# A change to a kernel

A Trainium2 kernel in raw Bass. Each change is traced through the code before it is run; then its result is given, and at the end why.

## The inputs

The reference program's inputs, by name, type and shape:

~~~text
x: float32 [64, 32, 512]
itok_B_0_15: int32 [64]
itok_Bx16_0_63: int32 [64, 16]
itok_B_207_1644: int32 [64]
itok_B_0_7: int32 [64]
L0_cond_weights: float32 [16, 32, 32]
L0_ffn_qweight: int32 [64, 512]
L0_ffn_qzeros: int32 [4, 64]
L0_ffn_scales: float16 [4, 512]
L0_ffn_bias: float16 [512]
L1_cond_Wq: float32 [4096, 512]
L1_cond_Wk: float32 [1024, 512]
L1_cond_Wv: float32 [1024, 512]
L1_cond_Wo: float32 [512, 4096]
L1_cond_q_norm_w: float32 [128]
L1_cond_k_norm_w: float32 [128]
L1_cond_k_cache: float32 [64, 32, 8, 128]
L1_cond_v_cache: float32 [64, 32, 8, 128]
L1_ffn_W_up: float32 [512, 512]
L1_ffn_gate_w: float32 [4, 512]
L1_ffn_expert_bias: float32 [4]
L1_ffn_lora_A: float32 [4, 8, 512]
L1_ffn_lora_B: float32 [4, 512, 8]
L2_cond_W: float32 [512, 512]
L2_cond_lora_A: float32 [16, 512, 16]
L2_cond_lora_B: float32 [16, 16, 512]
L2_ffn_w1q: float32 [1376, 128]
L2_ffn_a1: float32 [2, 512]
L2_ffn_b1: float32 [1376, 2]
L2_ffn_w3q: float32 [1376, 128]
L2_ffn_a3: float32 [2, 512]
L2_ffn_b3: float32 [1376, 2]
L2_ffn_w2q: float32 [512, 344]
L2_ffn_a2: float32 [2, 1376]
L2_ffn_b2: float32 [512, 2]
L3_cond_W: float32 [512, 512]
L3_cond_Wr: float32 [8, 512]
L3_cond_A: float32 [8, 16, 512]
L3_cond_B: float32 [8, 512, 16]
L3_ffn_qweight_t: int8 [512, 512]
L3_ffn_wscale: float32 [512]
L3_ffn_bias: float32 [512]
~~~

## The kernel

This version passes the check below. Parts that the changes do not touch are left out, as marked.

~~~python
from contextlib import ExitStack
import numpy as np
import concourse.bass as bass
from concourse import mybir
F32 = mybir.dt.float32
BF16 = mybir.dt.bfloat16
F16 = mybir.dt.float16
I32 = mybir.dt.int32
U32 = mybir.dt.uint32
ALU = mybir.AluOpType
ACT = mybir.ActivationFunctionType
AX = mybir.AxisListType
P = 128
B, S, HID = 64, 32, 512
KC = HID // P
GB = P // S
GROUPS = B // GB
D = 128
# ... lines 19 to 59 left out
        self.projected, self.raw_copied, self.squared, self.summed = (sem(n) for n in ("projected", "raw_copied", "squared", "summed"))
# ... lines 61 to 64 left out
        self.passed = sem("passed")
        self.dma_k = [sem(f"dma_k{i}") for i in range(2)]
        self.dma_v = [sem(f"dma_v{i}") for i in range(2)]
ROPE_PARTS = [[(0, 12, 0)], [(12, HQH - 12, 0), (HQH, HKH, 2)]]
# ... lines 69 to 72 left out
def rotate(e, W, r, i, gathers=None):
# ... lines 74 to 77 left out
    done, powers = STEPS * r + STEPS1 * i, RSTEPS * r + 6 * i
    for t0, t1 in ((0, 1), (1, 2), (2, 3)) if i == 0 else ((3, NQT),):
# ... lines 80 to 89 left out
        done = done + 1
# ... lines 91 to 97 left out
    done = done + len(ROPE_PARTS[i])
    for half, (to, of) in enumerate(((0, H2), (H2, 0))):
# ... lines 100 to 106 left out
        done = done + len(ROPE_PARTS[i])
        e.wait_ge(rope_step, done)
        e.tensor_tensor(rot[:, h0:h1, to:to + H2], rot[:, h0:h1, to:to + H2], tmp[:, 0:n, :], ALU.add).then_inc(rope_step, 1)
        done = done + 1
    e.wait_ge(rope_step, done)
def attention(nc, sb, pb, sem, wqkv, wo, o_last, dma_wqkv, dma_wo, x1T_d, tab_d, y_d, A, ident, iota, seqf, v_rows, load_beside, W):
    k_sb, v_sb, bt, v_row, xT, tab = W.k_sb, W.v_sb, W.bt, W.v_row, W.xT, W.tab
    raw, v_raw, ss, rot, passed = W.raw, W.v_raw, W.ss, W.rot, W.passed
    csn, qkT, q_copied, placed = W.csn, W.qkT, W.q_copied, W.placed
    dma_k, dma_v, rows_ready, q_turned = W.dma_k, W.dma_v, W.rows_ready, W.q_turned
    projected, raw_copied, squared, summed, rstd_step, rope_step = W.projected, W.raw_copied, W.squared, W.summed, W.rstd_step, W.rope_step
# ... lines 118 to 172 left out
    first = lambda r: is_(r, 0)
# ... lines 174 to 177 left out
    with nc.Block() as block:
        @block.sync
        def _(e):
            def load_new(r, a):
                wait(e, weighed, UNITS * (r - 1) + HKH * (a + 1))
                e.wait_ge(raw_copied, NT * (r + 1))
                for h in range(HKH):
                    at = slice(h * D, h * D + D)
# ... lines 186 to 221 left out
        def _(e):
            def load_w(half):
                for t in range(NT):
                    at = slice(512 * t, 512 * t + 512)
# ... lines 226 to 243 left out
            def body(r, xg=None, weights=False):
                if last(r):
                    load_v(r, 2)
                    load_v(r, 3)
                    return
                rotate(e, W, r + 1, 0, lambda: load_v(r, 2))
                rotate(e, W, r + 1, 1)
                load_v(r, 3)
                e.wait_ge(raw_copied, NT * (r + 2))
                if xg is not None:
                    load_x(xg, (GROUPS // 2, GROUPS // 2), r + 2)
                if weights:
                    load_w(1)
                load_rows(r + 1)
                load_v(r + 1, 0)
                load_v(r + 1, 1)
# ... lines 260 to 278 left out
        def _(e):
# ... lines 280 to 331 left out
            def weigh(r, u):
# ... lines 333 to 367 left out
        def _(e):
# ... lines 369 to 380 left out
            def exp(r, u):
                n = UNITS * r + u
                e.wait_ge(masked, n + 1)
                e.activation(scores(u), scores(u), ACT.Exp, bias=nmax[:, u % 2:u % 2 + 1], scale=-1.0,
                             accum_out=rsum[:, u % 2:u % 2 + 1]).then_inc(exped, 1)
# ... lines 386 to 431 left out
        def _(e):
# ... lines 433 to 474 left out
            def turn(r, m):
                b, j = divmod(m, TURNS)
                rows, at = slice(S * b, S * b + S), slice(S * j, S * j + S)
# ... lines 478 to 521 left out
def embed(nc, sb, pb, sem, wqkv, wo, dma_wqkv, A, x1T_d, tab_d, ident, iota, dma_const, seqf, v_rows, W):
# ... lines 523 to 587 left out
    with nc.Block() as block:
        @block.sync
        def _(e):
# ... lines 591 to 601 left out
            for g in range(GROUPS):
# ... lines 603 to 605 left out
                if g in WEIGHTS_AT:
                    for t in WEIGHTS_AT[g]:
                        at = slice(512 * t, 512 * t + 512)
# ... lines 609 to 731 left out
        def _(e):
# ... lines 733 to 793 left out
            e.activation(W.k_sb[:, 0, NPP, :, :], W.qkT[:, 0, HQH:HT, :], ACT.Copy).then_inc(W.placed, 1)
            e.activation(warm[:, :], offs[:, :], ACT.Exp)
        @block.vector
        def _(e):
            done = [0]
            def step(ins):
                done[0] += 1
                ins.then_inc(chain_v, 1)
                e.wait_ge(chain_v, done[0])
            def spread(part):
                g0, g1 = MIX_PARTS[part]
                e.wait_ge(dma_mix[part], 16 * (g1 - g0))
                for b in range(GB):
                    at = slice(S * b, S * b + S)
                    e.tensor_copy(bd[at, g0:g1, at], packed[at, g0:g1, :]).then_inc(bd_ready, 1)
            e.wait_ge(dma_c, 32)
            e.tensor_scalar(row[:, :], cond[:, :], float(COND_C), offs[:, 0:1], ALU.mult, ALU.add).then_inc(row_ready, 1)
# ... lines 811 to 828 left out
            e.tensor_tensor(wd[:], diff, sc, ALU.mult).then_inc(deq, 1)
# ... lines 830 to 833 left out
            e.tensor_scalar(minus_sine, minus_sine, -1.0, None, ALU.mult).then_inc(minus, 1)
            for g in range(GROUPS):
# ... lines 836 to 839 left out
                e.tensor_tensor(s16[:, i, :], f16[:, i, :], bias[:], ALU.add).then_inc(sum_ready, 1)
                e.wait_ge(sum_ready, g + 1)
                wait(e, x1_turned, g - 2)
                e.tensor_tensor(x1[:, g % 3, :], xa[:, g % XB, :], s16[:, i, :], ALU.add).then_inc(x1_ready, 1)
# ... lines 844 to 849 left out
                if g in PROJECT_AT and PROJECT_AT[g] < NQT:
                    t = PROJECT_AT[g]
                    e.wait_ge(W.squared, t + 1)
                    e.tensor_reduce(W.ss[:, 4 * t:4 * t + 4], ps_p[bank_of(t)][:, :].rearrange("p (h d) -> p h d", h=4), AX.X, ALU.add).then_inc(W.summed, 1)
                if g in SUMS_AT:
                    to, of = SUMS_AT[g]
                    e.wait_ge(dma_fold, 16 * 5)
                    e.tensor_reduce(fold[to][:, :, 0:P], fold[of].rearrange("p k (j n) -> p k n j", j=KC), AX.X, ALU.add).then_inc(folded_v, 1)
E1, R1 = 4, 8
R2 = 16
HF = 1376
HC = HF // 4
LR = 2
E3, R3 = 8, 16
SPLITS = 3
TR0 = GB * R2
UX = HC + LR
UCH = [(0, P), (P, P), (2 * P, UX - 2 * P)]
BF = mybir.dt.bfloat16
I8 = mybir.dt.int8
QMAX = 127.0
I_STEPS = GROUPS // 2
# ... lines 872 to 874 left out
def inside(region, names):
    flat, views, at = region[:, :, :].rearrange("p k n -> p (k n)"), {}, 0
# ... lines 877 to 882 left out
def tail(nc, sb, pb, sem, there, wo, o_last, dma_beside, A, x1T_d, y_d, out_d, ident):
    w = {}
    loads = []
    after = inside(wo, AFTER)
# ... lines 887 to 901 left out
    iota8 = weight("iota8", [P, E3])
# ... lines 903 to 905 left out
    w1q = weight("w1q", [P, HF])
    w3q = weight("w3q", [P, HF])
    b1x = weight("b1x", [P, HF])
    b3x = weight("b3x", [P, HF])
    a2 = weight("a2", [P, LR, HF])
    w2x = weight("w2x", [P, len(UCH), HID])
    w3 = weight("w3", [P, KC, HID])
    wra = weight("wra", [P, KC, E3 + E3 * R3])
    b3 = weight("b3", [E3 * R3, HID])
# ... lines 915 to 919 left out
    langf = sb("c_langf", [P, GROUPS], F32)
# ... lines 921 to 923 left out
    yin, a, cc = (two(n, [P, HID]) for n in ("yin", "a", "cc"))
    x1, x2, x3, xb = (two(n, [P, HID]) for n in ("x1T", "x2T", "x3T", "xbT"))
    outb, iscT, ds = two("out", [P, HID]), two("iscT", [P, P]), two("ds", [P, HID])
# ... lines 927 to 929 left out
    lg, mx = two("lg", [P, 8]), two("mx", [P, 8])
    ix, ixf = two("ix", [P, 8], U32), two("ixf", [P, 8])
    oh, oh1 = two("oh", [P, 8]), two("oh1", [P, 8])
    zm, zmT = two("zm", [P, E1 * R1]), two("zmT", [P, P])
    xrm = two("xrm", [P, P])
    sT = two("sT", [P, P])
    ts, td = two("ts", [P, P], BF), two("td", [P, P])
    b1s, b3s = sb("c_b1s", [P, HF], BF), sb("c_b3s", [P, HF], BF)
    sg = two("sg", [P, 2, HC])
    u = two("u", [P, HF])
    us, usT = two("us", [P, UX]), two("usT", [P, len(UCH), P])
    junk = two("junk", [P, LR, HC])
    tt2 = two("tt2", [P, LR, 3])
    lb8 = two("lb8", [P, 8])
    dm, ex, dn, wt = (two(n, [P, 1]) for n in ("dm", "ex", "dn", "wt"))
    gx = two("gx", [P, E3, R3])
    hg = two("hg", [P, P])
    amax, isc, inv = (two(n, [P, 1]) for n in ("amax", "isc", "inv"))
    qf, qb, qT = two("qf", [P, HID]), two("qb", [P, HID], BF), two("qT", [P, KC, P], BF)
    bank = [[pb(f"c_ps{p}{i}", [P, 512], F32) for i in range(4)] for p in range(2)]
    def four(t):
        return t[:, :].rearrange("p (k n) -> p k n", k=KC)
# ... lines 952 to 957 left out
    setup, passed, padded = sem("c_setup"), sem("c_passed"), sem("c_padded")
# ... lines 959 to 962 left out
    event = {n: sem("c_" + n) for n in (
        "a_sum", "a_turned", "a_copied", "z_done", "z_masked", "z_turned", "z_copied", "delta", "x2_ready",
        "xr_done", "xr_masked", "c_done", "c_copied", "t_done", "t_split",
        "u_summed", "us_turned", "usT_copied", "x3_done", "x3_ready", "x3_biased", "c3_half", "diff_ready", "exp_ready",
        "g_ready", "g_turned", "g_copied", "c3_done", "c3_copied", "q_ready", "q_turned", "qT_copied", "isc_copied", "d_done", "d_scaled", "d_rescaled", "out_ready")}
    gated, silued, multiplied, low_ranked = (sem("c_" + n) for n in ("gated", "silued", "multiplied", "low_ranked"))
    chunk_summed = sem("c_chunk_summed")
    with nc.Block() as block:
        both = (0, 1)
        row = lambda d, i: d[bass.ds(i, 1), :, :].rearrange("a p n -> (a p) n")
        @block.sync
        def _(e):
# ... lines 975 to 979 left out
            def load(k, p):
                g = 2 * k + p
                e.dma_start(four(x1[p]), x1T_d[bass.ds(g, 1), :, :, :].rearrange("a p k n -> (a p) k n")).then_inc(dma_x1[p], 16)
                for b in range(GB):
                    c = e.value_load(idx2[0:1, bass.ds(g * GB + b, 1)], min_val=0, max_val=15)
                    e.dma_start(A2g[p][:, :, R2 * b:R2 * b + R2], A["c_lora_a"][bass.ds(c, 1), :, :, :].rearrange("a p k r -> (a p) k r")).then_inc(dma_ab[p], 16)
                    e.dma_start(B2g[p][R2 * b:R2 * b + R2, :], A["b2f"][bass.ds(c, 1), :, :].rearrange("a r n -> (a r) n")).then_inc(dma_ab[p], 16)
# ... lines 987 to 991 left out
            e.sem_inc(stored[0], 16)
            e.wait_ge(o_copied, 1)
            e.dma_start(y_d[ROUNDS - 1, :, :], outb[1][:, :]).then_inc(stored[1], 16)
            def store(k, p):
                e.wait_ge(event["out_ready"], 2 * k + p + 1)
                e.dma_start(row(out_d, 2 * k + p), outb[p][:, :]).then_inc(stored[p], 16)
            def body(k, first=False, last=False):
                if not last:
                    for p in both:
                        e.wait_ge(event["c_done"], 2 * k + p + 1)
                        load(k + 1, p)
                if not last:
                    for p in both:
                        e.wait_ge(event["a_turned"], 2 * (k + 1) + p + 1)
                        if not (isinstance(k, int) and k == I_STEPS - 2):
                            load_y(k + 2, p)
                if not first:
                    for p in both:
                        store(k - 1, p)
# ... lines 1011 to 1021 left out
            for p in both:
                e.wait_ge(stored[p], 16 * (I_STEPS + 1))
# ... lines 1024 to 1033 left out
        def _(e):
# ... lines 1035 to 1039 left out
            def turn4(k, p, src, ready, done, id_=ident, to=None):
# ... lines 1041 to 1043 left out
                m.then_inc(event[done], 1)
            def product(p, weights, n, b, lhs, start=True, stop=True, at=0):
                for c in range(KC):
                    m = e.matmul(bank[p][b][:, at:at + n], lhs[:, c, :], weights[:, c, :], start=start and c == 0, stop=stop and c == KC - 1)
                return m
            def turned_product(to, weights, parts, rhs, start=True, stop=True, quarters=range(KC)):
                for j in quarters:
                    for c in range(parts):
                        m = e.matmul(four(to)[:, j, :], weights[:, c, j * P:(j + 1) * P], rhs[:, c, :],
                                     start=start and j == 0 and c == 0, stop=stop and j == KC - 1 and c == parts - 1)
                return m
            def turn_a(k, p):
                if not first(k):
                    e.wait_ge(silued, 8 * (k - 1) + 4 + p + 1)
                turn4(k, p, a, "a_sum", "a_turned")
            def gate_logits(k, p):
                e.wait_ge(event["a_copied"], 2 * k + p + 1)
                if not first(k):
                    e.wait_ge(silued, 8 * (k - 1) + 6 + p + 1)
                product(p, gz, E1 + E1 * R1, 2, aT[p]).then_inc(event["z_done"], 1)
            def up(k, p, quarters=range(KC)):
                if not first(k):
                    e.wait_ge(multiplied, 8 * (k - 1) + 4 + p + 1)
                turned_product(bank[p][1], wup, KC, aT[p], stop=False, quarters=quarters)
            def delta(k):
                for p in both:
                    e.wait_ge(event["z_masked"], 2 * k + p + 1)
                    e.transpose(bank[p][0][0:E1 * R1, 0:P], zm[p][:, :], ident[:, :]).then_inc(event["z_turned"], 1)
                for p in both:
                    e.wait_ge(event["z_copied"], 2 * k + p + 1)
                    turned_product(bank[p][1], lb1[:, :].unsqueeze(1), 1, zmT[p][:, :].unsqueeze(1), start=False).then_inc(event["delta"], 1)
            def states(k, p):
                e.wait_ge(event["x2_ready"], 2 * k + p + 1)
                e.wait_ge(dma_ab[p], 16 * 2 * GB * (k + 1))
                if first(k):
                    e.wait_ge(dma_low, 32)
                for c in range(KC):
                    m = e.matmul(bank[p][2][:, 0:P], A2g[p][:, c, :], four(x2[p])[:, c, :], start=c == 0, stop=c == KC - 1)
                m.then_inc(event["xr_done"], 1)
                for c in range(KC):
                    e.matmul(bank[p][1][:, 0:P], w2f[:, c, 0:P], four(x2[p])[:, c, :], start=c == 0, stop=False)
            def states_end(k):
                for p in both:
                    e.wait_ge(event["xr_masked"], 2 * k + p + 1)
                    e.matmul(bank[p][2][:, P:2 * P], B2g[p][:, P:FOLDED], xrm[p][:, :], start=True, stop=True).then_inc(event["t_done"], 1)
                    e.matmul(bank[p][1][:, 0:P], B2g[p][:, 0:P], xrm[p][:, :], start=False, stop=True).then_inc(event["c_done"], 1)
            def quantised(k, p):
                e.wait_ge(event["q_ready"], 2 * k + p + 1)
                e.transpose(bank[p][0][:, 0:P], isc[p][:, 0:1].broadcast_to([P, P]), ident[:, :])
                turn4(k, p, qb, "q_ready", "q_turned", identb, four(bank[p][3][:, 0:256].bitcast(BF)))
# ... lines 1094 to 1169 stand in the diff
            e.wait_ge(dma_beside, 16 * len(BESIDE))
            e.wait_ge(padded, 3)
            for p in both:
                turn_a(0, p)
            out_product(11, HQH)
            for p in both:
                gate_logits(0, p)
                up(0, p)
            delta(0)
            for p in both:
                states(0, p)
            states_end(0)
# ... lines 1182 to 1188 stand in the diff
                e.wait_ge(event[ready], 2 * k + p + 1)
                e.activation(to, of, func, **more).then_inc(event[done], 1)
            def turned_a(k, p):
                copy(k, p, aT[p][:, :, :], four(bank[p][0]), "a_turned", "a_copied")
            def turned_z(k):
                for p in both:
                    copy(k, p, zmT[p][0:E1 * R1, :], bank[p][0][0:E1 * R1, 0:P], "z_turned", "z_copied")
            def state(k):
                for p in both:
                    copy(k, p, sT[p][:, :], bank[p][1][:, 0:P], "c_done", "c_copied")
            def quantised(k, p):
                copy(k, p, qT[p][:, :, :], four(bank[p][3][:, 0:256].bitcast(BF)), "q_turned", "qT_copied")
                copy(k, p, iscT[p][:, :], bank[p][0][:, 0:P], "q_turned", "isc_copied")
            def scale_d(k, p):
                e.wait_ge(event["d_done"], 2 * k + p + 1)
                for c in range(KC):
                    m = e.activation(four(ds[p])[:, c, :], four(bank[p][3])[:, c, :], ACT.Copy, scale=wsc[:, c:c + 1])
                m.then_inc(event["d_scaled"], 1)
            def add_bias(k, p):
                e.wait_ge(event["x3_ready"], 2 * k + p + 1)
# ... lines 1209 to 1245 stand in the diff
            e.wait_ge(o_done, 1)
            e.activation(outb[1][:, :], bank[1][3][:, :], ACT.Copy).then_inc(o_copied, 1)
            turned_z(0)
            state(0)
# ... lines 1250 to 1258 stand in the diff
                e.memset(lg[p][:, :], -3.4e38)
                for t in (zmT, xrm, B2g, ts):
                    e.memset(t[p][:, :], 0.0)
                m = e.memset(usT[p][:, :, :], 0.0)
            m.then_inc(padded, 1)
            e.wait_ge(padded, 1)
            for p in both:
                e.tensor_copy(B2g[p][TR0:P, P + TR0:FOLDED], ident[TR0:P, TR0:P]).then_inc(padded, 1)
            HEAD, CH = 26, 50
            done = [0]
            def step(ins):
                done[0] = done[0] + 1
                ins.then_inc(chain, 1)
                e.wait_ge(chain, done[0])
                e.sem_inc(passed, 1)
            def sum_halves(k):
                for p in both:
                    e.wait_ge(dma_y[p], 16 * (k + 1))
                    e.wait_ge(dma_yb[p], 16 * (k + 1))
                    e.tensor_tensor(a[p][:, :], a[p][:, :], yin[p][:, :], ALU.add).then_inc(event["a_sum"], 1)
            def route(k):
                for p in both:
                    e.wait_ge(event["z_done"], 2 * k + p + 1)
                    step(e.tensor_tensor(lg[p][:, 0:E1], bank[p][2][:, 0:E1], ebias[:, :], ALU.add))
                    step(e.max(mx[p][:, :], lg[p][:, :]))
                    step(e.max_index(ix[p][:, :], mx[p][:, :], lg[p][:, :]))
                    step(e.tensor_copy(ixf[p][:, :], ix[p][:, :]))
                    step(e.tensor_scalar(oh[p][:, 0:E1], iota8[:, 0:E1], ixf[p][:, 0:1], None, ALU.is_equal))
                    e.tensor_tensor(zm[p][:, :].rearrange("p (e r) -> p e r", e=E1), bank[p][2][:, E1:E1 + E1 * R1].rearrange("p (e r) -> p e r", e=E1),
                                    oh[p][:, 0:E1].unsqueeze(2).broadcast_to([P, E1, R1]), ALU.mult).then_inc(event["z_masked"], 1)
            def second(k, p):
                e.wait_ge(event["delta"], 2 * k + p + 1)
                e.wait_ge(dma_x1[p], 16 * (k + 1))
                e.tensor_tensor(x2[p][:, :], x1[p][:, :], bank[p][1][:, :], ALU.add).then_inc(event["x2_ready"], 1)
            def mask_states(k, p):
                e.wait_ge(event["xr_done"], 2 * k + p + 1)
                e.tensor_tensor(xrm[p][:, :], bank[p][2][:, 0:P], bmask[:, :], ALU.mult).then_inc(event["xr_masked"], 1)
            def split_low_rank(k, p):
                e.wait_ge(event["t_done"], 2 * k + p + 1)
                own = slice(TR0, P)
                part = lambda n: part_of[own, SPLITS - 1 + n:SPLITS + n]
                t = bank[p][2][own, P:2 * P]
                step(e.tensor_copy(ts[p][own, :], t))
                step(e.scalar_tensor_tensor(td[p][own, :], ts[p][own, :], part(0), t, ALU.mult, ALU.add))
# ... lines 1303 to 1349 stand in the diff
                step(e.tensor_scalar(isc[p][:, :], amax[p][:, :], 1.0 / QMAX, None, ALU.mult))
                step(e.tensor_scalar(amax[p][:, :], isc[p][:, :], 1e-12, None, ALU.max))
                step(e.reciprocal(inv[p][:, :], amax[p][:, :]))
                step(e.tensor_scalar(qf[p][:, :], cc[p][:, :], inv[p][:, 0:1], MAGIC, ALU.mult, ALU.add))
                step(e.tensor_scalar(qf[p][:, :], qf[p][:, :], -MAGIC, QMAX, ALU.add, ALU.min))
                e.tensor_scalar(qb[p][:, :], qf[p][:, :], -QMAX, None, ALU.max).then_inc(event["q_ready"], 1)
            def output(k, p):
                e.wait_ge(event["d_scaled"], 2 * k + p + 1)
                e.wait_ge(event["isc_copied"], 2 * k + p + 1)
                e.tensor_tensor(four(ds[p]), four(ds[p]), iscT[p][:, :].unsqueeze(1).broadcast_to([P, KC, P]), ALU.mult).then_inc(event["d_rescaled"], 1)
                e.wait_ge(event["d_rescaled"], 2 * k + p + 1)
# ... lines 1361 to 1387 stand in the diff
                    step(e.tensor_copy(parts[:, :], b))
                    step(e.scalar_tensor_tensor(b, parts[:, :], part_of[:, i:i + 1], b, ALU.mult, ALU.add))
                e.tensor_copy(parts[:, :], b).then_inc(setup, 1)
            split(b1x, b1s)
            sum_halves(0)
            split(b3x, b3s)
            e.wait_ge(dma_w, 16 * len(AT_ONCE))
            e.tensor_copy(langf[:, :], langi[:, :]).then_inc(setup, 1)
            e.tensor_copy(qwb[:], q8[:].rearrange("p k n -> p (k n)").bitcast(I8).rearrange("p (k n) -> p k n", k=KC)).then_inc(setup, 1)
            route(0)
            for p in both:
                second(0, p)
            e.wait_ge(setup, 4)
            sum_halves(1)
            for p in both:
                mask_states(0, p)
            for p in both:
                split_low_rank(0, p)
            assert done[0] == HEAD, done
            e.wait_ge(dma_after, 16 * len(AFTER_OUT))
            body(0)
            assert done[0] == HEAD + CH, done
# ... lines 1410 to 1418 stand in the diff
    y_d = nc.dram_tensor("y_scratch", (ROUNDS, P, HID), F32, kind="Internal").ap()
    A = dict(A)
    A["c_w2f"] = nc.dram_tensor("fold_scratch", (P, KC, FOLDED), F32, kind="Internal").ap()
    A["b2f"] = nc.dram_tensor("fold_b_scratch", (STATES, R2, FOLDED), F32, kind="Internal").ap()
    def tools(ctx):
        return (lambda n, s, d: ctx.enter_context(nc.sbuf_tensor(n, s, d)),
                lambda n, s, d: ctx.enter_context(nc.psum_tensor(n, s, d)))
    with ExitStack() as whole:
        sem = lambda n: whole.enter_context(nc.semaphore(n))
        sb, _ = tools(whole)
        ident = sb("ident_sb", [P, P], F32)
        iota = sb("iota_sb", [P, KEYS], F32)
# ... lines 1431 to 1433 left out
        with ExitStack() as both:
# ... lines 1435 to 1443 left out
            with ExitStack() as round_0:
                W = Shared(tools(round_0)[0], sem)
                with ExitStack() as ctx:
                    sb, pb = tools(ctx)
                    embed(nc, sb, pb, sem, wqkv, wo, dma_tiles, A, x1T_d, tab_d, ident, iota, dma_const, seqf, v_rows, W)
                with ExitStack() as ctx:
                    sb, pb = tools(ctx)
                    attention(nc, sb, pb, sem, wqkv, wo, o_last, dma_wqkv, dma_wo, x1T_d, tab_d, y_d, A, ident, iota, seqf, v_rows, load_beside, W)
            with ExitStack() as ctx:
                sb, pb = tools(ctx)
                tail(nc, sb, pb, sem, there, wo, o_last, dma_beside, A, x1T_d, y_d, out, ident)
# ... lines 1455 to 1459 left out
def laid_out(i):
# ... lines 1461 to 1509 left out
    at = (tok - TR0) // (2 * LR)
# ... lines 1511 to 1516 left out
    w2x = np.concatenate([i["L2_ffn_w2q"].T, i["L2_ffn_b2"].T, np.zeros((3 * P - UX, HID), np.float32)], 0)
# ... lines 1518 to 1536 left out
~~~

## The check

Each version is built for the chip and then run in the instruction-level simulator with its race detector on. The run must end, and the outputs must be finite and agree with the reference within bounds. A version can fail by a data race, a semaphore race, a deadlock, NaN or inf, wrong values, a read of memory that it has not written, or a refusal by the build. The simulator fills memory that was never written with NaN and refuses most reads of bytes that still belong to an earlier tile.

## Change 1, to the kernel above

~~~diff
--- before.py
+++ after.py
@@ -1094,76 +1094,106 @@
             def last_product(k, p):
                 e.wait_ge(event["qT_copied"], 2 * k + p + 1)
                 turned_product(bank[p][3], qwb, KC, qT[p]).then_inc(event["d_done"], 1)
-            def gates(k, more):
+            def gates_of(k, p, j, freed):
+                at = slice(j * HC, (j + 1) * HC)
+                if j == 0:
+                    e.wait_ge(event["c_copied"], 2 * k + p + 1)
+                if j == 1 and not first(k):
+                    e.wait_ge(event["d_scaled"], 2 * (k - 1) + p + 1)
+                if j >= 2:
+                    e.wait_ge(multiplied, freed)
+                outs = [bank[p][2 * (j % 2) + i][:, 0:HC] for i in range(2)]
+                for o, wq in zip(outs, (w1q, w3q)):
+                    e.matmul(o, sT[p][:, :], wq[:, at], start=True, stop=False)
+                if j == 0:
+                    e.wait_ge(event["t_split"], 2 * k + p + 1)
+                    if first(k):
+                        e.wait_ge(setup, 4)
+                for o, bs in zip(outs, (b1s, b3s)):
+                    m = e.matmul(o, ts[p][:, :], bs[:, at], start=False, stop=True)
+                m.then_inc(gated, 1)
+            def gates(k):
                 for j in range(4):
-                    if j == 3 and more:
+                    if j == 3:
                         turn_a(k + 1, 0)
-                    at = slice(j * HC, (j + 1) * HC)
                     for p in both:
-                        if j == 0:
-                            e.wait_ge(event["c_copied"], 2 * k + p + 1)
-                        if j == 1 and not first(k):
-                            e.wait_ge(event["d_scaled"], 2 * (k - 1) + p + 1)
-                        if j >= 2:
-                            e.wait_ge(multiplied, 8 * k + 2 * j + p - 3)
-                        outs = [bank[p][2 * (j % 2) + i][:, 0:HC] for i in range(2)]
-                        for o, wq in zip(outs, (w1q, w3q)):
-                            e.matmul(o, sT[p][:, :], wq[:, at], start=True, stop=False)
-                        if j == 0:
-                            e.wait_ge(event["t_split"], 2 * k + p + 1)
-                            if first(k):
-                                e.wait_ge(setup, 4)
-                        for o, bs in zip(outs, (b1s, b3s)):
-                            m = e.matmul(o, ts[p][:, :], bs[:, at], start=False, stop=True)
-                        m.then_inc(gated, 1)
-            def down(k, more):
+                        gates_of(k, p, j, 8 * k + 2 * j + p - 3)
+            def turn_us(k, p, summed):
+                e.wait_ge(event["u_summed"], 2 * k + p + 1)
+                e.wait_ge(low_ranked, summed)
+                for c, (o, n) in enumerate(UCH):
+                    m = e.transpose(four(bank[p][0])[0:n, c, :], us[p][:, o:o + n], ident[:, :])
+                m.then_inc(event["us_turned"], 1)
+            def down(k, p):
+                e.wait_ge(event["usT_copied"], 2 * k + p + 1)
+                turned_product(bank[p][3], w2x, len(UCH), usT[p]).then_inc(event["x3_done"], 1)
+            def router(k, p, routed):
+                e.wait_ge(event["x3_ready"], 2 * k + p + 1)
+                if routed:
+                    e.wait_ge(event["z_masked"], 2 * (k + 1) + p + 1)
+                product(p, wra, E3 + E3 * R3, 2, four(x3[p])).then_inc(event["c3_half"], 1)
+            def turn_g(k, p):
+                e.wait_ge(event["g_ready"], 2 * k + p + 1)
+                e.transpose(bank[p][2][:, 2 * P:3 * P], gx[p][:, :, :].rearrange("p e r -> p (e r)"), ident[:, :]).then_inc(event["g_turned"], 1)
+            def third_low_rank(k, p):
+                e.wait_ge(event["g_copied"], 2 * k + p + 1)
+                e.matmul(bank[p][3][:, :], hg[p][:, :], b3[:, :], start=False, stop=True).then_inc(event["c3_done"], 1)
+            def second_half(k):
                 if first(k):
                     e.wait_ge(dma_w, 16 * len(AT_ONCE))
                     e.wait_ge(dma_after, 16 * len(AFTER_OUT))
                 for p in both:
-                    e.wait_ge(event["u_summed"], 2 * k + p + 1)
-                    e.wait_ge(low_ranked, 8 * k + p + 7)
-                    for c, (o, n) in enumerate(UCH):
-                        m = e.transpose(four(bank[p][0])[0:n, c, :], us[p][:, o:o + n], ident[:, :])
-                    m.then_inc(event["us_turned"], 1)
-                for p in both:
-                    e.wait_ge(event["usT_copied"], 2 * k + p + 1)
-                    turned_product(bank[p][3], w2x, len(UCH), usT[p]).then_inc(event["x3_done"], 1)
-                for p in both:
-                    e.wait_ge(event["x3_ready"], 2 * k + p + 1)
-                    if more:
-                        e.wait_ge(event["z_masked"], 2 * (k + 1) + p + 1)
-                    product(p, wra, E3 + E3 * R3, 2, four(x3[p])).then_inc(event["c3_half"], 1)
+                    turn_us(k, p, 8 * k + p + 7)
+                for p in both:
+                    down(k, p)
+                for p in both:
+                    router(k, p, True)
                 for p in both:
                     product(p, w3, HID, 3, four(x3[p]), stop=False)
                 for p in both:
-                    if p and more:
+                    if p:
                         up(k + 1, 1, range(2))
-                    e.wait_ge(event["g_ready"], 2 * k + p + 1)
-                    e.transpose(bank[p][2][:, 2 * P:3 * P], gx[p][:, :, :].rearrange("p e r -> p (e r)"), ident[:, :]).then_inc(event["g_turned"], 1)
-                for p in both:
-                    e.wait_ge(event["g_copied"], 2 * k + p + 1)
-                    e.matmul(bank[p][3][:, :], hg[p][:, :], b3[:, :], start=False, stop=True).then_inc(event["c3_done"], 1)
-            def body(k, more=True):
-                gates(k, more)
-                if more:
-                    turn_a(k + 1, 1)
-                    gate_logits(k + 1, 0)
-                    up(k + 1, 0, range(2))
-                    gate_logits(k + 1, 1)
-                    up(k + 1, 0, range(2, KC))
-                down(k, more)
-                if more:
-                    up(k + 1, 1, range(2, KC))
-                    delta(k + 1)
-                    states(k + 1, 0)
+                    turn_g(k, p)
+                for p in both:
+                    third_low_rank(k, p)
+            def last_pair(k):
+                for j in range(4):
+                    gates_of(k, 0, j, 8 * k + j - 1)
+                for j in range(2):
+                    gates_of(k, 1, j, 0)
+                turn_us(k, 0, 8 * k + 4)
+                gates_of(k, 1, 2, 8 * k + 5)
+                down(k, 0)
+                gates_of(k, 1, 3, 8 * k + 6)
+                router(k, 0, False)
+                product(0, w3, HID, 3, four(x3[0]), stop=False)
+                turn_us(k, 1, 8 * k + 8)
+                turn_g(k, 0)
+                down(k, 1)
+                third_low_rank(k, 0)
+                router(k, 1, False)
+                product(1, w3, HID, 3, four(x3[1]), stop=False)
+                turn_g(k, 1)
+                third_low_rank(k, 1)
+                for p in both:
+                    quantised(k, p)
+                    last_product(k, p)
+            def body(k):
+                gates(k)
+                turn_a(k + 1, 1)
+                gate_logits(k + 1, 0)
+                up(k + 1, 0, range(2))
+                gate_logits(k + 1, 1)
+                up(k + 1, 0, range(2, KC))
+                second_half(k)
+                up(k + 1, 1, range(2, KC))
+                delta(k + 1)
+                states(k + 1, 0)
                 quantised(k, 0)
-                if more:
-                    states(k + 1, 1)
+                states(k + 1, 1)
                 last_product(k, 0)
                 quantised(k, 1)
-                if more:
-                    states_end(k + 1)
+                states_end(k + 1)
                 last_product(k, 1)
             first = lambda k: isinstance(k, int) and k == 0
             out_product(0, 11)
@@ -1182,7 +1212,7 @@
             body(0)
             with e.Fori(1, I_STEPS - 1) as k:
                 body(k)
-            body(I_STEPS - 1, more=False)
+            last_pair(I_STEPS - 1)
         @block.scalar
         def _(e):
             def copy(k, p, to, of, ready, done, func=ACT.Copy, **more):
@@ -1209,37 +1239,69 @@
                 for c in range(KC):
                     m = e.activation(four(xb[p])[:, c, :], four(x3[p])[:, c, :], ACT.Identity, bias=bias3[:, c:c + 1])
                 m.then_inc(event["x3_biased"], 1)
-            def body(k, more=True):
+            def squash(k, p, j, n, freed):
+                e.wait_ge(gated, n)
+                if j >= 2:
+                    e.wait_ge(multiplied, freed)
+                e.activation(sg[p][:, j % 2, :], bank[p][2 * (j % 2)][:, 0:HC], ACT.Silu).then_inc(silued, 1)
+            def turned_us(k, p):
+                e.wait_ge(event["us_turned"], 2 * k + p + 1)
+                e.activation(usT[p][:, 0:2, :], four(bank[p][0])[:, 0:2, :], ACT.Copy)
+                e.activation(usT[p][0:UCH[2][1], 2, :], four(bank[p][0])[0:UCH[2][1], 2, :], ACT.Copy).then_inc(event["usT_copied"], 1)
+            def exponential(k, p):
+                copy(k, p, ex[p][:, :], dm[p][:, :], "diff_ready", "exp_ready", ACT.Exp)
+            def turned_g(k, p):
+                copy(k, p, hg[p][:, :], bank[p][2][:, 2 * P:3 * P], "g_turned", "g_copied")
+            def third_sums(k, p):
+                copy(k, p, cc[p][:, :], bank[p][3][:, :], "c3_done", "c3_copied")
+            def body(k):
                 for j in range(4):
-                    if j == 3 and more:
+                    if j == 3:
                         turned_a(k + 1, 0)
                     for p in both:
-                        e.wait_ge(gated, 8 * k + 2 * j + p + 1)
-                        if j >= 2:
-                            e.wait_ge(multiplied, 8 * k + 2 * j + p - 3)
-                        e.activation(sg[p][:, j % 2, :], bank[p][2 * (j % 2)][:, 0:HC], ACT.Silu).then_inc(silued, 1)
+                        squash(k, p, j, 8 * k + 2 * j + p + 1, 8 * k + 2 * j + p - 3)
                         if j == 0 and not (isinstance(k, int) and k == 0):
                             scale_d(k - 1, p)
-                if more:
-                    turned_a(k + 1, 1)
-                for p in both:
-                    e.wait_ge(event["us_turned"], 2 * k + p + 1)
-                    e.activation(usT[p][:, 0:2, :], four(bank[p][0])[:, 0:2, :], ACT.Copy)
-                    e.activation(usT[p][0:UCH[2][1], 2, :], four(bank[p][0])[0:UCH[2][1], 2, :], ACT.Copy).then_inc(event["usT_copied"], 1)
-                for p in both:
-                    copy(k, p, ex[p][:, :], dm[p][:, :], "diff_ready", "exp_ready", ACT.Exp)
+                turned_a(k + 1, 1)
+                for p in both:
+                    turned_us(k, p)
+                for p in both:
+                    exponential(k, p)
                 for p in both:
                     add_bias(k, p)
                 for p in both:
-                    copy(k, p, hg[p][:, :], bank[p][2][:, 2 * P:3 * P], "g_turned", "g_copied")
-                for p in both:
-                    copy(k, p, cc[p][:, :], bank[p][3][:, :], "c3_done", "c3_copied")
-                if more:
-                    turned_z(k + 1)
+                    turned_g(k, p)
+                for p in both:
+                    third_sums(k, p)
+                turned_z(k + 1)
                 for p in both:
                     quantised(k, p)
-                if more:
-                    state(k + 1)
+                state(k + 1)
+            def last_pair(k):
+                squash(k, 0, 0, 8 * k + 1, 0)
+                for p in both:
+                    scale_d(k - 1, p)
+                for j in range(1, 4):
+                    squash(k, 0, j, 8 * k + j + 1, 8 * k + j - 1)
+                for j in range(2):
+                    squash(k, 1, j, 8 * k + j + 5, 0)
+                turned_us(k, 0)
+                for j in range(2, 4):
+                    squash(k, 1, j, 8 * k + j + 5, 8 * k + j + 3)
+                exponential(k, 0)
+                turned_us(k, 1)
+                e.wait_ge(event["out_ready"], 2 * k - 1)
+                add_bias(k, 0)
+                turned_g(k, 0)
+                third_sums(k, 0)
+                exponential(k, 1)
+                e.wait_ge(event["out_ready"], 2 * k)
+                add_bias(k, 1)
+                turned_g(k, 1)
+                third_sums(k, 1)
+                for p in both:
+                    quantised(k, p)
+                    scale_d(k, p)
             e.wait_ge(padded, 1)
             for p in both:
                 turned_a(0, p)
@@ -1250,9 +1312,7 @@
             body(0)
             with e.Fori(1, I_STEPS - 1) as k:
                 body(k)
-            body(I_STEPS - 1, more=False)
-            for p in both:
-                scale_d(I_STEPS - 1, p)
+            last_pair(I_STEPS - 1)
         @block.vector
         def _(e):
             for p in both:
@@ -1303,47 +1363,43 @@
                 step(e.tensor_copy(ts[p][own, :], td[p][own, :]))
                 step(e.scalar_tensor_tensor(td[p][own, :], ts[p][own, :], part(1), td[p][own, :], ALU.mult, ALU.add))
                 e.tensor_copy(ts[p][own, :], td[p][own, :]).then_inc(event["t_split"], 1)
-            def gate(k):
-                for j in range(4):
-                    for p in both:
-                        n = 8 * k + 2 * j + p + 1
-                        at = slice(j * HC, (j + 1) * HC)
-                        e.wait_ge(silued, n)
-                        e.tensor_tensor(u[p][:, at], sg[p][:, j % 2, :], bank[p][2 * (j % 2) + 1][:, 0:HC], ALU.mult).then_inc(multiplied, 1)
-                        e.wait_ge(multiplied, n)
-                        if j:
-                            if j > 1:
-                                e.wait_ge(chunk_summed, 4 * k + 2 * (j - 2) + p + 1)
-                            e.tensor_tensor(us[p][:, 0:HC], us[p][:, 0:HC] if j > 1 else u[p][:, 0:HC], u[p][:, at],
-                                            ALU.add).then_inc(chunk_summed if j < 3 else event["u_summed"], 1)
-                            e.wait_ge(low_ranked, n - 2)
-                        e.sem_inc(passed, 1)
-                        for i in range(LR):
-                            m = e.tensor_tensor_reduce(out=junk[p][:, i, :], in0=u[p][:, at], in1=a2[:, i, at], scale=0.5, scalar=tt2[p][:, i, j - 1:j] if j else 0.0,
-                                                       op0=ALU.mult, op1=ALU.add, accum_out=tt2[p][:, i, j:j + 1] if j < 3 else us[p][:, HC + i:HC + i + 1])
-                        m.then_inc(low_ranked, 1)
-            def third(k):
-                for p in both:
-                    e.wait_ge(event["x3_done"], 2 * k + p + 1)
-                    e.tensor_tensor(x3[p][:, :], x2[p][:, :], bank[p][3][:, :], ALU.add).then_inc(event["x3_ready"], 1)
-                for p in both:
-                    step(e.tensor_scalar(oh[p][:, :], iota8[:, :], langf[:, bass.ds(2 * k + p, 1)], 5.0, ALU.is_equal, ALU.mult))
-                    e.wait_ge(event["c3_half"], 2 * k + p + 1)
-                    step(e.tensor_tensor(lb8[p][:, :], bank[p][2][:, 0:E3], oh[p][:, :], ALU.add))
-                    step(e.max(mx[p][:, :], lb8[p][:, :]))
-                    step(e.max_index(ix[p][:, :], mx[p][:, :], lb8[p][:, :]))
-                    step(e.tensor_copy(ixf[p][:, :], ix[p][:, :]))
-                    e.tensor_tensor(dm[p][:, :], mx[p][:, 1:2], mx[p][:, 0:1], ALU.subtract).then_inc(event["diff_ready"], 1)
-                for p in both:
-                    e.wait_ge(event["exp_ready"], 2 * k + p + 1)
-                    step(e.tensor_scalar(dn[p][:, :], ex[p][:, :], 1.0, None, ALU.add))
-                    step(e.reciprocal(wt[p][:, :], dn[p][:, :]))
-                    step(e.tensor_tensor(dn[p][:, :], ex[p][:, :], wt[p][:, :], ALU.mult))
-                    e.tensor_scalar(oh[p][:, :], iota8[:, :], ixf[p][:, 0:1], wt[p][:, 0:1], ALU.is_equal, ALU.mult)
-                    step(e.tensor_scalar(oh1[p][:, :], iota8[:, :], ixf[p][:, 1:2], dn[p][:, 0:1], ALU.is_equal, ALU.mult))
-                    step(e.tensor_tensor(oh[p][:, :], oh[p][:, :], oh1[p][:, :], ALU.add))
-                    e.scalar_tensor_tensor(gx[p][:, :, :], bank[p][2][:, E3:E3 + E3 * R3].rearrange("p (e r) -> p e r", e=E3), 2.0,
-                                           oh[p][:, :].unsqueeze(2).broadcast_to([P, E3, R3]), ALU.mult, ALU.mult).then_inc(event["g_ready"], 1)
+            def gate(k, p, j, n, summed, ranked):
+                at = slice(j * HC, (j + 1) * HC)
+                e.wait_ge(silued, n)
+                e.tensor_tensor(u[p][:, at], sg[p][:, j % 2, :], bank[p][2 * (j % 2) + 1][:, 0:HC], ALU.mult).then_inc(multiplied, 1)
+                e.wait_ge(multiplied, n)
+                if j:
+                    if j > 1:
+                        e.wait_ge(chunk_summed, summed)
+                    e.tensor_tensor(us[p][:, 0:HC], us[p][:, 0:HC] if j > 1 else u[p][:, 0:HC], u[p][:, at],
+                                    ALU.add).then_inc(chunk_summed if j < 3 else event["u_summed"], 1)
+                    e.wait_ge(low_ranked, ranked)
+                e.sem_inc(passed, 1)
+                for i in range(LR):
+                    m = e.tensor_tensor_reduce(out=junk[p][:, i, :], in0=u[p][:, at], in1=a2[:, i, at], scale=0.5, scalar=tt2[p][:, i, j - 1:j] if j else 0.0,
+                                               op0=ALU.mult, op1=ALU.add, accum_out=tt2[p][:, i, j:j + 1] if j < 3 else us[p][:, HC + i:HC + i + 1])
+                m.then_inc(low_ranked, 1)
+            def third(k, p):
+                e.wait_ge(event["x3_done"], 2 * k + p + 1)
+                e.tensor_tensor(x3[p][:, :], x2[p][:, :], bank[p][3][:, :], ALU.add).then_inc(event["x3_ready"], 1)
+            def choose(k, p):
+                step(e.tensor_scalar(oh[p][:, :], iota8[:, :], langf[:, bass.ds(2 * k + p, 1)], 5.0, ALU.is_equal, ALU.mult))
+                e.wait_ge(event["c3_half"], 2 * k + p + 1)
+                step(e.tensor_tensor(lb8[p][:, :], bank[p][2][:, 0:E3], oh[p][:, :], ALU.add))
+                step(e.max(mx[p][:, :], lb8[p][:, :]))
+                step(e.max_index(ix[p][:, :], mx[p][:, :], lb8[p][:, :]))
+                step(e.tensor_copy(ixf[p][:, :], ix[p][:, :]))
+                e.tensor_tensor(dm[p][:, :], mx[p][:, 1:2], mx[p][:, 0:1], ALU.subtract).then_inc(event["diff_ready"], 1)
+            def weigh(k, p):
+                e.wait_ge(event["exp_ready"], 2 * k + p + 1)
+                step(e.tensor_scalar(dn[p][:, :], ex[p][:, :], 1.0, None, ALU.add))
+                step(e.reciprocal(wt[p][:, :], dn[p][:, :]))
+                step(e.tensor_tensor(dn[p][:, :], ex[p][:, :], wt[p][:, :], ALU.mult))
+                e.tensor_scalar(oh[p][:, :], iota8[:, :], ixf[p][:, 0:1], wt[p][:, 0:1], ALU.is_equal, ALU.mult)
+                step(e.tensor_scalar(oh1[p][:, :], iota8[:, :], ixf[p][:, 1:2], dn[p][:, 0:1], ALU.is_equal, ALU.mult))
+                step(e.tensor_tensor(oh[p][:, :], oh[p][:, :], oh1[p][:, :], ALU.add))
+                e.scalar_tensor_tensor(gx[p][:, :, :], bank[p][2][:, E3:E3 + E3 * R3].rearrange("p (e r) -> p e r", e=E3), 2.0,
+                                       oh[p][:, :].unsqueeze(2).broadcast_to([P, E3, R3]), ALU.mult, ALU.mult).then_inc(event["g_ready"], 1)
             def quantise(k, p):
                 e.wait_ge(event["c3_copied"], 2 * k + p + 1)
                 step(e.tensor_reduce(amax[p][:, :], cc[p][:, :], AX.X, ALU.max, apply_absolute_value=True))
@@ -1361,27 +1417,51 @@
                 e.wait_ge(event["x3_biased"], 2 * k + p + 1)
                 e.wait_ge(stored[p], 16 * (k + 1))
                 e.tensor_tensor(outb[p][:, :], ds[p][:, :], xb[p][:, :], ALU.add).then_inc(event["out_ready"], 1)
-            def body(k, more=True):
+            def body(k):
                 done[0] = HEAD + CH * k
-                gate(k)
-                if more:
-                    route(k + 1)
+                for j in range(4):
+                    for p in both:
+                        gate(k, p, j, 8 * k + 2 * j + p + 1, 4 * k + 2 * (j - 2) + p + 1, 8 * k + 2 * j + p - 1)
+                route(k + 1)
                 if not (isinstance(k, int) and k == 0):
                     for p in both:
                         output(k - 1, p)
-                third(k)
-                if more and not (isinstance(k, int) and k == I_STEPS - 2):
+                for p in both:
+                    third(k, p)
+                for p in both:
+                    choose(k, p)
+                for p in both:
+                    weigh(k, p)
+                if not (isinstance(k, int) and k == I_STEPS - 2):
                     sum_halves(k + 2)
                 quantise(k, 0)
-                if more:
-                    second(k + 1, 0)
-                    second(k + 1, 1)
+                second(k + 1, 0)
+                second(k + 1, 1)
                 quantise(k, 1)
-                if more:
-                    for p in both:
-                        mask_states(k + 1, p)
-                    for p in both:
-                        split_low_rank(k + 1, p)
+                for p in both:
+                    mask_states(k + 1, p)
+                for p in both:
+                    split_low_rank(k + 1, p)
+            def last_pair(k):
+                done[0] = HEAD + CH * k
+                own = lambda p, j: gate(k, p, j, 8 * k + 4 * p + j + 1, 4 * k + 2 * p + j - 1, 8 * k + 4 * p + j)
+                for j in range(4):
+                    own(0, j)
+                for j in range(3):
+                    own(1, j)
+                third(k, 0)
+                own(1, 3)
+                choose(k, 0)
+                output(k - 1, 0)
+                weigh(k, 0)
+                output(k - 1, 1)
+                third(k, 1)
+                choose(k, 1)
+                weigh(k, 1)
+                for p in both:
+                    quantise(k, p)
+                for p in both:
+                    output(k, p)
             e.wait_ge(dma_beside, 16 * len(BESIDE))
             def split(b, parts):
                 for i in range(SPLITS - 1):
@@ -1410,9 +1490,7 @@
             with e.Fori(1, I_STEPS - 2) as k:
                 body(k)
             body(I_STEPS - 2)
-            body(I_STEPS - 1, more=False)
-            for p in both:
-                output(I_STEPS - 1, p)
+            last_pair(I_STEPS - 1)
 def program(nc, A, out):
     x1T_d = nc.dram_tensor("x1T_scratch", (GROUPS, P, KC, P), F32, kind="Internal").ap()
     tab_d = nc.dram_tensor("rope_scratch", (GROUPS, P, 2, D // 2), F32, kind="Internal").ap()
~~~

### Trace

1. The diff, hunk by hunk.
   - Tensor queue: `gates`/`down` are split into `gates_of`, `turn_us`, `down`, `router`, `turn_g`, `third_low_rank`, `second_half`; a new `last_pair` replaces `body(I_STEPS - 1, more=False)`. Touches `bank[p][0..3]`, `gated`, `us_turned`, `x3_done`, `c3_half`, `g_turned`, `c3_done`.
   - Scalar queue: `squash`, `turned_us`, `exponential`, `turned_g`, `third_sums`, and a new `last_pair` that absorbs the trailing `scale_d`. Touches `sg`, `usT`, `ex`, `xb`, `hg`, `cc`, `silued`.
   - Vector queue: `gate`, `third`, `choose`, `weigh` per half, and a new `last_pair` that absorbs the trailing `output`. Touches `u`, `us`, `tt2`, `junk`, `multiplied`, `chunk_summed`, `low_ranked`, `done`.
   - No new allocation, name or shape.

2. Bodies before the last pair. `gates(k)` passes `8 * k + 2 * j + p - 3`, the old number. The vector body passes n = 8k+2j+p+1, summed 4k+2(j-2)+p+1, ranked n-2 = 8k+2j+p-1, all as before. `second_half` keeps the old order with `more` true. Nothing moves there, and `turn_us` receives 8k+p+7.

3. Let k = I_STEPS-1 = 15 if GROUPS is 32 (`B // GB` = 64//4 = 16, so GROUPS = 16, I_STEPS = 8, k = 7). The new vector order of `multiplied` is p0 j0..3 as 8k+1..4, then p1 j0..3 as 8k+5..8. `own` gives n = 8k+4p+j+1, which matches.
   Scalar's `silued` order is p0 j0; j1..3; p1 j0, j1, j2, j3: 8k+1..8. It matches the vector's.
   Tensor's `gated` order is p0 j0..3, p1 j0, j1, j2, j3: 8k+1..8. Scalar waits 8k+1, 8k+j+1 (8k+2..4), then 8k+j+5 (8k+5..8). It matches.

4. Reuse waits. Tensor p0 j=2 overwrites banks 0,1 last read at p0 j0, `multiplied` 8k+1; `freed` is 8k+2-1 = 8k+1. For j=3 it is 8k+2, right. For p1 j2 it needs 8k+5 and gets 8k+5; for j3 it needs 8k+6 and gets 8k+6. Scalar `sg` reuse: p0 j gives 8k+j-1, right; p1 gives 8k+j+3, so 8k+5 and 8k+6, right. `sg` at j = 0 and 1 was read by the previous body's `multiplied` up to 8k, unwaited in the old code too; `gated` of j=0 follows `c_copied`, which follows vector's `mask_states(k)` via `c_done`, all after the previous gate on vector, so the order is carried.

5. `chunk_summed`: two per half, previous total 4k. Order now: p0 j1 → 4k+1, p0 j2 → 4k+2, p1 j1 → 4k+3, p1 j2 → 4k+4. `summed` = 4k+2p+j-1: p0 j2 waits 4k+1, p0 j3 4k+2, p1 j2 4k+3, p1 j3 4k+4. Right.
   `low_ranked`: `ranked` = 8k+4p+j is the count after j-1 of the same half; p0 j1 waits 8k+1, p1 j1 waits 8k+5, right. At j=0 there is no wait, and `tt2[p][:, i, 0]` is written again, as before; its prior readers belong to an earlier body, whose later `low_ranked` waits cover them.

6. `turn_us`: p0 waits `low_ranked` 8k+4, p1 8k+8. Bank 0 of p is overwritten by transposes: last reader was scalar's j2 Silu, and bank 1's was vector; `u_summed` comes after vector j3, which needs `silued` of j3, later than j2 on scalar. Covered. `u_summed` increments p0 then p1: 2k+1, 2k+2. Between `third(k, 0)` and `own(1, 3)` nothing disturbs that.

7. Is there a cycle? Tensor issues p0 j0..3, p1 j0, j1, then `turn_us(0)`, which needs vector p0 j3. p1 j1 first waits `d_scaled` ≥ 2(k-1)+2; scalar performs `scale_d(k-1, p)` for both right after p0 j0. Tensor p0 j1 waits `d_scaled` 2(k-1)+1. `scale_d(k-1,1)` waits `d_done` 2(k-1)+2, issued by `last_product(k-1,1)` before. No cycle.
   Scalar then does p1 j0, j1, and `turned_us(0)`, waiting `us_turned` 2k+1. Tensor gives it after low_ranked 8k+4; vector reaches that after p0 j3 with nothing else. Then tensor `gates_of(1,2)` waits multiplied 8k+5: vector p1 j0 needs silued 8k+5, given. Then `down(0)` waits `usT_copied`, given. `gates_of(1,3)` waits 8k+6. Scalar squash p1 j2 gated 8k+7, then j3 gated 8k+8: fine. Vector: own(1,2) needs silued 8k+7; `third(k,0)` needs `x3_done` 2k+1, from `down(0)`; fine. own(1,3) needs silued 8k+8; fine.

8. `down(0)` overwrites bank 3 of p0, read by vector p0 j3 (`multiplied` 8k+4), ordered by `turn_us`. `router(0)` writes bank 2 of p0, read by scalar j3 Silu before vector j3. Then `product(0, w3, ..., 3)` overwrites bank 3 after `x3_ready` 2k+1, whose producer was the reader. Right. `routed` false matches the old `more` false.

9. Scalar continues with `exponential(0)` waiting `diff_ready` from `choose(0)`, which needs `c3_half` 2k+1 from `router(0)`. Then `turned_us(1)` waits `us_turned` 2k+2, tensor `turn_us(1)` needs `u_summed` 2k+2 and 8k+8 from own(1,3): given before `choose(0)`. Vector meanwhile `output(k-1,0)` waits `d_scaled`, `isc_copied`, `x3_biased` of k-1 and `stored`: `isc_copied` and `x3_biased` are earlier than the last pair on scalar, and `d_scaled` comes from `scale_d(k-1, p)` right after p0 j0; `stored[0]` needs 16k, from sync's store of k-2. Sync stores k-2 inside body(k-1): available. Then `weigh(0)` waits `exp_ready` 2k+1, `output(k-1,1)`.
   Scalar waits `out_ready` 2k-1: groups before k-1 give 2(k-1) = 2k-2, so p0 of k-1 is 2k-1, right; p1 is 2k. These guard `xb` reuse by `add_bias`, formerly held by `x3_ready` following `output(k-1)` on vector; now `third(k,0)` precedes `output`, and the wait stands in.

10. What else depended on output(k-1) before third(k)? `x3[p]` is overwritten by `third(k,0)`: readers are tensor k-1 and scalar's `add_bias(k-1)`. `add_bias(k-1)` is long before on scalar; vector's `silued` waits of 8k+1 imply it. `ds` is rewritten by `scale_d(k, p)`, after `d_done` 2k+p+1, which follows `quantise(k)` on vector, after both outputs: covered. `scale_d(k-1,1)` early in scalar writes `ds[1]`, last read by `output(k-2,1)` in body(k-1), before. `iscT` is rewritten by scalar `quantised(k, p)` after `q_turned`, after `quantise(k, p)`, after `output(k-1,1)`. Covered.
    `oh[0]` is shared by `choose` and `weigh` only; `route` is absent. The `output` lines inserted between use `ds` and `outb`.

11. Step count. `step` sets `done` at HEAD+CH*k = 26+50*7 = 376 and increments; the previous body fills 50. `choose` has 5 steps, `weigh` 5, `quantise` 6 or so, in serial order; no cross-queue waits on `chain` are printed. `passed` is only incremented here. Closed.

12. Tail on tensor: `turn_us(1)` then `turn_g(0)` waits `g_ready` 2k+1: vector `weigh(0)` needs `exp_ready`, given before scalar's `turned_us(1)`. `down(1)` waits `usT_copied` 2k+2. `third_low_rank(0)` waits `g_copied` 2k+1: scalar `turned_g(0)` after `add_bias(0)`. Vector `third(k,1)` needs `x3_done` 2k+2, from `down(1)`, before `third_low_rank(0)`. `router(1)` then waits `x3_ready` 2k+2, fine. `choose(1)`, scalar `exponential(1)` after `third_sums(0)` (`c3_done` 2k+1, given), `weigh(1)`, `turn_g(1)`: `g_ready` 2k+2. Finish.
    `turn_g(0)` writes bank 2 columns 256:384; vector's read of that bank in `weigh(0)` is complete at `g_ready`. Its start flag clears bits only.

13. End: tensor `quantised(0)` transposes `isc` into bank 0 and `qb` into bank 3. Bank 3 is read by `third_sums(0)`, and `q_ready` follows `c3_copied`. `last_product(0)` waits `qT_copied`; scalar does `quantised(0)`, `scale_d(0)`, then `quantised(1)`. Tensor `quantised(1)` waits only `q_ready` 2k+2. No cycle. `isc_copied` follows `qT_copied` on scalar, while `last_product` writes bank 3 and not bank 0. Vector `output(k, 0)` needs `stored[0]` ≥ 16(k+1), sync's store of k-1, which waits `out_ready` 2k-1 and 2k.
    Sync order: body(k, last) stores k-1 p0 on `out_ready` 2(k-1)+1, then p1; both come from vector's middle. Closed.

14. Waits lost with `more` false: the old `second_half` waits `dma_w`, `dma_after` only for first(k), and k=7 is not first. `us[0]` and `usT[0]` are written again by p0 while p1 of the pair lags: separate buffers. `usT[0]` was read by `down(k-1, 0)`, long done by `x3_done`. `u[1]`/`us[1]` rewritten by p1 j0/j1 after `us_turned` of k-1, seen through `x3_done`.
    `hg`, `cc`, `gx` of k are each after the same-half chain of k-1. `cc[0]` is read by `quantise(k-1,0)`, before on vector; `c3_done` 2k+1 follows from `g_ready`, later on vector. Closed.

15. Weighing. Every count in the reordered last pair matches, and no wait cycle was found. The riskiest new access is `add_bias` rewriting `xb` while `output(k-1, p)` may still read it; `e.wait_ge(event["out_ready"], 2 * k - 1)` and its sibling `2 * k` close it. The left-out sync lines remain a small doubt. The forecast is a pass.

Verdict before the run: it passes the check (chance of passing: 84 in 100).

### Result

The version passed the check. It also gave the right result on a Trainium2 chip.

## Why change 1 passed

A near version failed with a data race:

~~~text
RaceCondition: Single-core race (core 0)
READ(c_xbT0) without proper synchronization with prior op WRITE(c_xbT0) which is Activation instruction #2063, but this READ is only synchronized with Activation instructions through #2059.
Prior Instruction I-14768 : ACT Activation wait:S[c_x3_ready]>=15 out=[dt.float32@c_xbT0_set:[[512, 128], [1, 128]]] in=[dt.float32@c_x3T0_set:[[512, 128], [1, 128]], dt.float32@c_bias3_set:[[4, 128], [1, 1]], 1, 0] func=ActivationFunctionType.Identity 
[cut]
~~~

From that version to this one:

~~~diff
--- before.py
+++ after.py
@@ -1128,7 +1128,7 @@
                 e.wait_ge(event["usT_copied"], 2 * k + p + 1)
                 turned_product(bank[p][3], w2x, len(UCH), usT[p]).then_inc(event["x3_done"], 1)
-            def router(k, p, more):
+            def router(k, p, routed):
                 e.wait_ge(event["x3_ready"], 2 * k + p + 1)
-                if more:
+                if routed:
                     e.wait_ge(event["z_masked"], 2 * (k + 1) + p + 1)
                 product(p, wra, E3 + E3 * R3, 2, four(x3[p])).then_inc(event["c3_half"], 1)
@@ -1291,8 +1291,10 @@
                 exponential(k, 0)
                 turned_us(k, 1)
+                e.wait_ge(event["out_ready"], 2 * k - 1)
                 add_bias(k, 0)
                 turned_g(k, 0)
                 third_sums(k, 0)
                 exponential(k, 1)
+                e.wait_ge(event["out_ready"], 2 * k)
                 add_bias(k, 1)
                 turned_g(k, 1)
~~~

The place most easily broken is `xb`. In the passing loop body the vector queue runs `output(k - 1, p)` before `third(k, p)`, so `x3_ready` reaches `add_bias(k, p)` only after the old `xb` has been read. `last_pair` calls `third(k, 0)` first and `output(k - 1, 0)` after `choose(k, 0)`, so `x3_ready` no longer carries that order for half 0. For half 1 it still does, since `output(k - 1, 1)` stands before `third(k, 1)`.

The added `e.wait_ge(event["out_ready"], 2 * k - 1)` restores it; `e.wait_ge(event["out_ready"], 2 * k)` states for half 1 an order that `x3_ready` already gives. GROUPS is 64 // 4 = 16, I_STEPS is 8 and k is 7, so they ask for 13 and 14, the counts after `output(6, 0)` and `output(6, 1)`.

The near version lacks exactly these two waits. Its message names a write to `c_xbT0` by I-14768, waiting `S[c_x3_ready]>=15`, and 2 * 7 + 0 + 1 = 15, so this is `add_bias(7, 0)`. The message does not name the reader; it is `output(6, 0)`, since `output(7, 0)` waits for `x3_biased` 15. Of `x3_biased`, `output(6, 0)` asks only 13, which `add_bias(6, 0)` already met.

The rule comes from the code and the message: a rewrite on another engine than the reader's needs a wait that follows the old value's last read. No run removed only one of the two waits.

The trace in hindsight. The forecast was right. Step 9 decided it: it saw that `third(k,0)` now precedes `output` and that "the wait stands in" for `xb`; recounted with k = 7, the waits are 13 and 14. It is too wide in counting the half-1 wait as a stand-in too: `output(k-1,1)` still precedes `third(k,1)`, so `x3_ready` still holds that order.

Step 14 is false in "the old `second_half` waits `dma_w`": the old function holding those waits was `down(k, more)`; its condition `first(k)` is indeed false at k = 7.

The counts of steps 3 to 6 recompute correctly, and step 11's CH = 50 agrees with the printed steps. Steps 9 and 13 rest partly on sync's calls to `body`, which are left out; the pass settles that doubt of step 15 and the no-cycle finding of steps 7 and 12.

To carry over. When a peeled last iteration reorders one engine's work, check each buffer whose rewrite was ordered only because a signal followed the old value's read on that engine. If the signal now comes before the read, look for a wait on an event raised by the read itself or by a later compute instruction on that engine, and recount its value per half.
